# A change to a kernel

A Trainium2 kernel in Tile for eight cores. Each change is traced through the code before it is run; then its result is given, and at the end why.

## The inputs

From the reference program:

~~~python
kernel_name = 'mk_flamingo_gated_d1_seqx_r4_d6f9ee'
~~~

The reference program's inputs, by name, type and shape, before any split over the cores:

~~~text
x: bfloat16 [16, 100, 512]
ctx_512: bfloat16 [16, 361, 128]
g_xattn: bfloat16 [1]
g_ffn: bfloat16 [1]
L0_xattn_Wq: bfloat16 [512, 512]
L0_xattn_Wkv_expand: bfloat16 [1024, 128]
L0_xattn_Wout: bfloat16 [512, 512]
L0_ffn_router_w: bfloat16 [512, 8]
L0_ffn_gate_w: bfloat16 [8, 512, 1024]
L0_ffn_up_w: bfloat16 [8, 512, 1024]
L0_ffn_down_w: bfloat16 [8, 1024, 512]
~~~

## The kernel

This version passes the check below.

~~~python
from contextlib import ExitStack
from concourse import bass, libnrt, mybir
from concourse.kernels.custom_comms.operand import get_peer_info
BF = mybir.dt.bfloat16
F32 = mybir.dt.float32
AF = mybir.ActivationFunctionType
ALU = mybir.AluOpType
AX = mybir.AxisListType
T = 100
H = 512
NH = 16
HD = 32
NE = 8
NI = 1024
C = 128
GROUPS = [list(range(8))]
NEG = -1.0e30
OFF = 200
FW = 520
def input_shard_spec():
    all8 = ("core_a", "core_b", "hbm")
    return {
        "x": (all8, None, None),
        "ctx_512": (all8, None, None),
        "L0_ffn_gate_w": (all8, None, None),
        "L0_ffn_up_w": (all8, None, None),
        "L0_ffn_down_w": (all8, None, None),
    }
def kernel(tc, ins, outs):
    with ExitStack() as st:
        emit(tc, st, ins, outs[0])
def emit(tc, st, ins, out):
    nc = tc.nc
    cst = st.enter_context(tc.sbuf_pool(name="cst", bufs=1))
    wk = st.enter_context(tc.sbuf_pool(name="wk", bufs=2))
    pp_ = st.enter_context(tc.psum_pool(name="ps", bufs=2))
    BUFS = {"tp": 2, "s": 2, "mm": 2, "pr": 2}
    def ps(shape, dt, tag):
        return pp_.tile(shape, dt, name=tag, tag=tag, bufs=BUFS[tag])
    def sb(shape, dt, name):
        return cst.tile(shape, dt, name=name)
    x, ctx = ins["x"], ins["ctx_512"]
    x_sb = sb([T, 2, H], BF, "x_sb")
    ctx_sb = sb([T, 2, 128], BF, "ctx_sb")
    wq_sb = [sb([128, 2, H], BF, f"wq_sb{i}") for i in range(2)]
    wkv_sb = sb([128, 8, 128], BF, "wkv_sb")
    wo_sb = sb([128, 4, H], BF, "wo_sb")
    rw_sb = sb([128, 4, NE], BF, "rw_sb")
    g_sb = sb([128, 2], BF, "g_sb")
    gw = sb([128, 4, NI], BF, "gw")
    uw = sb([128, 4, NI], BF, "uw")
    dw = sb([128, 8, H], BF, "dw")
    wq_v = ins["L0_xattn_Wq"][:, :].rearrange("(o p) f -> p o f", p=128)
    for b in range(2):
        nc.sync.dma_start(out=x_sb[:, b, :], in_=x[b])
    for i in range(2):
        nc.sync.dma_start(out=wq_sb[i][:], in_=wq_v[:, 2 * i:2 * i + 2])
    nc.sync.dma_start(out=wkv_sb[:], in_=ins["L0_xattn_Wkv_expand"][:, :].rearrange("(p o) f -> p o f", p=128))
    nc.sync.dma_start(out=ctx_sb[:], in_=ctx[:, 0:T, :].rearrange("b p f -> p b f"))
    nc.sync.dma_start(out=wo_sb[:], in_=ins["L0_xattn_Wout"][:, :].rearrange("(o p) f -> p o f", p=128))
    nc.sync.dma_start(out=g_sb[:, 0:1], in_=ins["g_xattn"][:].unsqueeze(0).broadcast_to([128, 1]))
    nc.sync.dma_start(out=g_sb[:, 1:2], in_=ins["g_ffn"][:].unsqueeze(0).broadcast_to([128, 1]))
    nc.sync.dma_start(out=rw_sb[:], in_=ins["L0_ffn_router_w"][:, :].rearrange("(o p) f -> p o f", p=128))
    nc.sync.dma_start(out=gw[:], in_=ins["L0_ffn_gate_w"][0].rearrange("(o p) f -> p o f", p=128))
    nc.sync.dma_start(out=uw[:], in_=ins["L0_ffn_up_w"][0].rearrange("(o p) f -> p o f", p=128))
    nc.sync.dma_start(out=dw[:], in_=ins["L0_ffn_down_w"][0].rearrange("(o p) f -> p o f", p=128))
    idn = sb([128, 128], BF, "idn")
    zw = sb([128, 256], BF, "zw")
    warm = sb([128, 1], F32, "warm")
    mask1 = sb([T, 4, T], BF, "mask1")
    q_bd = [sb([128, 4, 4, T], BF, f"q_bd{b}") for b in range(2)]
    selB = sb([116, NH, T], BF, "selB")
    ltri = sb([128, 128], BF, "ltri")
    ones = sb([128, 128], BF, "ones")
    v_aug = sb([T, 2, NH, HD + 1], BF, "v_aug")
    mhalf = sb([T, 2], F32, "mhalf")
    rhsB = [sb([116, T], BF, f"rhsB{b}") for b in range(2)]
    pT = [sb([T, NH, 128], BF, f"pT{b}") for b in range(2)]
    iotaL = sb([T, 2, 8, 16], BF, "iotaL")
    iotaC = sb([128, C], BF, "iotaC")
    rank8 = sb([T, NE], F32, "rank8")
    tg = sb([128, 2], F32, "tg")
    xn = sb([T, 2, H], BF, "xn")
    xnT = sb([128, 4, 2, T], BF, "xnT")
    wqT = sb([128, 4, H], BF, "wqT")
    woT = sb([128, 4, H], BF, "woT")
    wkvT = sb([128, 8, 128], BF, "wkvT")
    ctxT = sb([128, 2, T], BF, "ctxT")
    kT = sb([128, 4, 2, T], BF, "kT")
    cm = sb([128, NE], BF, "cm")
    x2 = sb([T, 2, H], F32, "x2")
    x2b = sb([T, 2, H], BF, "x2b")
    xn2 = sb([T, 2, H], BF, "xn2")
    oh = sb([T, 2, NE], BF, "oh")
    pg = sb([T, 2], F32, "pg")
    tx = [sb([128, 2, FW], BF, f"tx{b}") for b in range(2)]
    rx = [sb([128, 2, FW], BF, f"rx{b}") for b in range(2)]
    ty = [sb([128, 2, H], BF, f"ty{b}") for b in range(2)]
    ry = [sb([128, 2, H], BF, f"ry{b}") for b in range(2)]
    fin = [[sb([T, 8, 256], BF, f"fin{b}{u}") for u in range(2)] for b in range(2)]
    selT = [sb([128, 2, T], BF, f"selT{b}") for b in range(2)]
    st.enter_context(tc.manual_schedule(engines={
        mybir.EngineType.PE, mybir.EngineType.Activation, mybir.EngineType.DVE, mybir.EngineType.Pool}))
    def copy(eng, out, in_):
        if eng == "a":
            nc.scalar.copy(out, in_)
        elif eng == "v":
            nc.vector.tensor_copy(out, in_)
        else:
            nc.gpsimd.tensor_copy(out, in_)
    def dummies(t, n, cols=128):
        for _ in range(n):
            nc.tensor.matmul(t, lhsT=zw[:, 0:t.shape[0]], rhs=zw[:, 0:cols], start=True, stop=True, skip_group_check=True)
    def run(*gens):
        gens = list(gens)
        while gens:
            for g in list(gens):
                if next(g, g) is g:
                    gens.remove(g)
    nc.vector.memset(zw[:], 0.0)
    nc.vector.memset(idn[:], 0.0)
    nc.vector.memset(selB[:], 0.0)
    nc.vector.memset(q_bd[0][:], 0.0)
    nc.vector.memset(mhalf[:], -0.5)
    nc.scalar.activation(warm[:], zw[:, 0:1], AF.Exp)
    nc.scalar.copy(q_bd[1][:].rearrange("p m j t -> p (m j t)"), zw[:, 0:1].broadcast_to([128, 16 * T]))
    nc.gpsimd.memset(mask1[:], 0.0)
    nc.gpsimd.affine_select(out=idn[:], in_=idn[:], pattern=[[-1, 128]], compare_op=ALU.not_equal, fill=1.0, base=0, channel_multiplier=1)
    nc.gpsimd.affine_select(out=selB[:], in_=selB[:], pattern=[[0, NH], [-1, T]], compare_op=ALU.not_equal, fill=1.0, base=-16, channel_multiplier=1)
    wp = ps([128, 256], F32, "pr")
    dummies(wp[:, 0:128], 30)
    nmr = [sb([T, 1], F32, f"nmr{b}") for b in range(2)]
    rs = [sb([T, 1], F32, f"rs{b}") for b in range(2)]
    mv = [sb([T, 2], F32, f"mv{b}") for b in range(2)]
    def stats(b, src):
        s_ = wk.tile([T, 6], F32, name="stats")
        nc.vector.bn_stats(s_[:], src)
        yield
        nc.vector.bn_aggr(mv[b][:], s_[:])
        yield
        nc.vector.tensor_scalar(rs[b][:], mv[b][:, 1:2], 1e-5, None, ALU.add)
        nc.gpsimd.tensor_tensor(rs[b][:], rs[b][:], mhalf[:, 0:1], ALU.pow)
        yield
    def norm_in(b):
        nc.vector.tensor_scalar(xn[:, b, :], x_sb[:, b, :], mv[b][:, 0:1], rs[b][:], ALU.subtract, ALU.mult)
    def norm_in_T(b, eng):
        tp = ps([128, 4, T], BF, "tp")
        for k in range(4):
            nc.tensor.transpose(tp[:, k, :], xn[:, b, k * 128:(k + 1) * 128], idn[0:T, 0:T])
        copy(eng, xnT[:, :, b, :], tp[:])
    def wT_group(dst, src, o, eng, tag="tp"):
        tp = ps([128, 4, 128], BF, tag)
        for k in range(4):
            nc.tensor.transpose(tp[:, k, :], src[:, k * 128:(k + 1) * 128], idn[:])
        copy(eng, dst[:, :, o * 128:(o + 1) * 128], tp[:])
    def q_proj(b, engs):
        for u in range(2):
            pq = ps([128, 2, T], F32, "mm")
            for i in range(2):
                m = 2 * u + i
                for k in range(4):
                    nc.tensor.matmul(pq[:, i, :], lhsT=wqT[:, k, m * 128:(m + 1) * 128], rhs=xnT[:, k, b, :], start=(k == 0), stop=(k == 3))
            for j in range(4):
                p0 = 32 * j
                dst = q_bd[b][p0:p0 + 32, 2 * u:2 * u + 2, j]
                if engs[u] == "a":
                    nc.scalar.mul(dst, pq[p0:p0 + 32], HD ** -0.5)
                else:
                    nc.vector.tensor_scalar(dst, pq[p0:p0 + 32], HD ** -0.5, None, ALU.mult)
            yield
    def wkv_T(hf, eng, tag="tp"):
        tp = ps([128, 4, 128], BF, tag)
        for k in range(4):
            nc.tensor.transpose(tp[:, k, :], wkv_sb[:, hf * 4 + k, :], idn[:])
        copy(eng, wkvT[:].rearrange("l m r -> l (m r)").rearrange("l (p o) -> l o p", o=8)[:, hf * 4:hf * 4 + 4, :], tp[:])
    def ctx_T(eng, tag="tp"):
        tp = ps([128, 2, T], BF, tag)
        for b in range(2):
            nc.tensor.transpose(tp[:, b, :], ctx_sb[:, b, :], idn[0:T, 0:T])
        copy(eng, ctxT[:], tp[:])
    def k_projs(engs):
        for m2 in range(2):
            k_proj(m2, engs[m2])
            yield
    def k_proj(m2, eng):
        pk = ps([128, 2, 2 * T], F32, "s")
        for i in range(2):
            nc.tensor.matmul(pk[:, i, :], lhsT=wkvT[:, 2 * m2 + i, :], rhs=ctxT[:].rearrange("p b t -> p (b t)"), start=True, stop=True)
        copy(eng, kT[:, 2 * m2:2 * m2 + 2].rearrange("p m b t -> p m (b t)"), pk[:])
    def v_proj(b, eng):
        pv = ps([T, H], F32, "mm")
        nc.tensor.matmul(pv[:], lhsT=ctxT[:, b, :], rhs=wkvT[:, 4:8, :].rearrange("p a b -> p (a b)"), start=True, stop=True)
        copy(eng, v_aug[:, b, :, 0:HD], pv[:].rearrange("p (h d) -> p h d", d=HD))
    run(stats(0, x_sb[:, 0, :]), stats(1, x_sb[:, 1, :]))
    wT_group(wqT, wq_sb[0][:, 0, :], 0, "a", "pr")
    norm_in(0)
    wT_group(wqT, wq_sb[0][:, 1, :], 1, "v", "pr")
    wT_group(wqT, wq_sb[1][:, 0, :], 2, "a", "s")
    norm_in_T(0, "v")
    wT_group(wqT, wq_sb[1][:, 1, :], 3, "v", "s")
    norm_in(1)
    wkv_T(0, "a", "tp")
    wkv_T(1, "a", "pr")
    ctx_T("v", "pr")
    nc.gpsimd.affine_select(out=selB[0:16], in_=selB[0:16], pattern=[[-1, NH], [0, T]], compare_op=ALU.not_equal, fill=1.0, base=0, channel_multiplier=1)
    nc.gpsimd.affine_select(out=mask1[:], in_=mask1[:], pattern=[[0, 4], [-1, T]], compare_op=ALU.is_ge, fill=NEG, base=0, channel_multiplier=1)
    for b in range(2):
        nc.gpsimd.memset(rhsB[b][:], 0.0)
        nc.gpsimd.affine_select(out=rhsB[b][:], in_=rhsB[b][:], pattern=[[1, T]], compare_op=ALU.is_ge, fill=NEG, base=16, channel_multiplier=-1)
    run(q_proj(0, "va"), k_projs("av"))
    norm_in_T(1, "v")
    wT_group(woT, wo_sb[:, 0, :], 0, "a")
    nc.gpsimd.memset(v_aug[:, :, :, HD:HD + 1], 1.0)
    nc.gpsimd.memset(pT[0][:, :, T:128], 0.0)
    nc.gpsimd.memset(pT[1][:, :, T:128], 0.0)
    nc.gpsimd.memset(ones[:], 1.0)
    nc.gpsimd.memset(ltri[:], 1.0)
    nc.gpsimd.affine_select(out=ltri[:], in_=ltri[:], pattern=[[1, 128]], compare_op=ALU.is_gt, fill=0.0, base=0, channel_multiplier=-1)
    nc.gpsimd.iota(rank8[:], pattern=[[-1, NE]], base=8, channel_multiplier=0, allow_small_or_imprecise_dtypes=True)
    nc.gpsimd.iota(iotaL[:], pattern=[[16, 2], [0, 8], [1, 16]], base=-OFF, channel_multiplier=0, allow_small_or_imprecise_dtypes=True)
    nc.gpsimd.iota(iotaC[:], pattern=[[1, C]], base=-OFF, channel_multiplier=0, allow_small_or_imprecise_dtypes=True)
    for b in range(2):
        nc.gpsimd.memset(tx[b][:, :, H:FW], 0.0)
        for u in range(2):
            nc.gpsimd.memset(fin[b][u][:], 0.0)
    def router_constants():
        pm = ps([128, NE], F32, "mm")
        for k in range(4):
            nc.tensor.matmul(pm[:], lhsT=ones[:], rhs=rw_sb[:, k, :], start=(k == 0), stop=(k == 3))
        nc.vector.tensor_scalar(cm[:], pm[:], -1.0 / H, None, ALU.mult)
    def exchange(dst, src, ns, stream, **kw):
        with tc.collective(replica_groups=GROUPS, shared_outs=[dst], sems=1, stream=stream) as cc:
            (recv,) = cc.sems
            inc = cc.remote_dma_broadcast_einops(dst, src, remote_sem=recv, **kw)
            cc.wait_inc(recv, inc, acquire=[dst], expected_ns=ns)
    def to_rank0(b, src):
        with tc.collective(replica_groups=GROUPS, shared_outs=[fin[b][0][:], fin[b][1][:]], sems=2, stream="f") as cc:
            for arm in tc.SwitchCoreId([mybir.EngineType.Pool], n=256):
                me = arm.logical % 8
                first = arm.logical - me
                def physical(rank):
                    p = libnrt.logical_to_physical_core_id(first + rank, arm.node_id_4, trn_type="TRN2")
                    return type(arm.pa).from_phys(p, node_id=arm.node_id_4)
                peer = get_peer_info(arm.pa, physical(0))
                for u in range(2):
                    cc.remote_dma(fin[b][u][:, me, :], src[u][:], remote_sem=cc.sems[u], pid=peer.peer_pid, routing_id=peer.peer_routing_id, dma_engine_mask=peer.peer_dma_mask)
                if me == 0:
                    n = sum(bin(get_peer_info(physical(r), physical(0)).peer_dma_mask).count("1") for r in range(8))
                    for u in range(2):
                        cc.wait_inc(cc.sems[u], n, acquire=[fin[b][u][:]], expected_ns=2500)
    negm = [sb([T, NH], BF, f"negm{b}") for b in range(2)]
    o_sb = [sb([T, NH, HD], BF, f"o_sb{b}") for b in range(2)]
    oT = [sb([128, 4, T], BF, f"oT{b}") for b in range(2)]
    x2T = [sb([128, 4, T], BF, f"x2T{b}") for b in range(2)]
    pr = [None, None]
    mx = [sb([T, 8], F32, f"mx{b}") for b in range(2)]
    sel = [sb([T, 2, 8, 16], BF, f"sel{b}") for b in range(2)]
    def s1(b, m):
        p = ps([T, 4, T], F32, "s")
        for j in range(4):
            nc.tensor.matmul(p[:, j, :], lhsT=q_bd[b][:, m, j, :], rhs=kT[:, m, b, :], start=(j == 0), stop=False, skip_group_check=True)
        nc.tensor.matmul(p[:], lhsT=idn[0:T, 0:T], rhs=mask1[:], start=False, stop=True, skip_group_check=True)
        nc.vector.tensor_reduce(negm[b][:, 4 * m:4 * m + 4], p[:], axis=AX.X, op=ALU.max, negate=True)
    def negT(b):
        tp = ps([NH, T], BF, "tp")
        nc.tensor.transpose(tp[:], negm[b][:], idn[0:T, 0:T])
        nc.vector.tensor_copy(rhsB[b][0:NH, :], tp[:])
    def s2(b, m):
        p = ps([T, 4, T], F32, "pr")
        for j in range(4):
            nc.tensor.matmul(p[:, j, :], lhsT=selB[:, 4 * m + j, :], rhs=rhsB[b][:], start=(j == 0), stop=False, skip_group_check=True)
        nc.tensor.matmul(p[:], lhsT=kT[:, m, b, :], rhs=q_bd[b][:, m], start=False, stop=True, skip_group_check=True)
        nc.scalar.activation(pT[b][:, 4 * m:4 * m + 4, 0:T], p[:], AF.Exp)
    po = {}
    def pv_mm(b, hf):
        po[hf] = ps([128, 8, HD + 1], F32, "mm")
        for i in range(8):
            h = hf * 8 + i
            nc.tensor.matmul(po[hf][:, i, :], lhsT=pT[b][:, h, :], rhs=v_aug[:, b, h, :], start=True, stop=True)
    def pv_norm(b, hf):
        rc = wk.tile([T, 8, 1], F32, name="rc")
        nc.vector.reciprocal(rc[:], po[hf][0:T, :, HD:HD + 1])
        yield
        nc.vector.tensor_tensor(o_sb[b][:, hf * 8:hf * 8 + 8, :], po[hf][0:T, :, 0:HD], rc[:].broadcast_to([T, 8, HD]), ALU.mult)
        yield
    def o_T(b):
        tp = ps([128, 4, T], BF, "tp")
        of = o_sb[b][:].rearrange("p h d -> p (h d)")
        for k in range(4):
            nc.tensor.transpose(tp[:, k, :], of[:, k * 128:(k + 1) * 128], idn[0:T, 0:T])
        nc.scalar.activation(oT[b][:], tp[:], AF.Copy, scale=tg[:, 0:1])
    def o_res(b, warmers=0):
        pr[b] = ps([T, H], F32, "s")
        dummies(pr[b][:, 0:128], warmers)
        nc.tensor.matmul(pr[b][:], lhsT=idn[0:T, 0:T], rhs=x_sb[:, b, :], start=True, stop=False)
    def o_proj(b):
        for k in range(4):
            nc.tensor.matmul(pr[b][:], lhsT=oT[b][:, k, :], rhs=woT[:, k, :], start=False, stop=(k == 3))
        nc.scalar.copy(x2b[:, b, :], pr[b][:])
    def stats2(b):
        yield from stats(b, pr[b][:])
        nc.gpsimd.tensor_scalar(nmr[b][:], mv[b][:, 0:1], rs[b][:], -1.0, ALU.mult, ALU.mult)
    def x2_T(b, warmers=0):
        tp = ps([128, 4, T], BF, "tp")
        for _ in range(warmers):
            nc.tensor.transpose(tp[:, 0, :], idn[0:T, :], idn[0:T, 0:T])
        for k in range(4):
            nc.tensor.transpose(tp[:, k, :], x2b[:, b, k * 128:(k + 1) * 128], idn[0:T, 0:T])
        nc.scalar.copy(x2T[b][:], tp[:])
    lgs = [None, None]
    def router_mm(b, warmers=0):
        lg = ps([T, 128], F32, "pr")
        dummies(lg[:], warmers)
        lg = lgs[b] = lg[:, 0:NE]
        for k in range(4):
            nc.tensor.matmul(lg, lhsT=x2T[b][:, k, :], rhs=rw_sb[:, k, :], start=(k == 0), stop=False)
            nc.tensor.matmul(lg, lhsT=x2T[b][:, k, :], rhs=cm[:], start=False, stop=(k == 3))
    def router(b):
        lg = lgs[b]
        nc.vector.max(mx[b][:], lg)
        yield
        cand = wk.tile([T, NE], F32, name="cand")
        nc.vector.scalar_tensor_tensor(cand[:], lg, mx[b][:, 0:1], rank8[:], ALU.is_equal, ALU.mult)
        yield
        mx2 = wk.tile([T, 8], F32, name="mx2")
        nc.vector.max(mx2[:], cand[:])
        yield
        nc.vector.tensor_scalar(oh[:, b, :], cand[:], mx2[:, 0:1], None, ALU.is_equal)
        yield
    def norm2(b):
        nc.scalar.activation(xn2[:, b, :], pr[b][:], AF.Identity, bias=nmr[b][:], scale=rs[b][:])
    def keep_x2(b):
        nc.scalar.copy(x2[:, b, :], pr[b][:])
    def place(b, warmers=0):
        pp = ps([T, 128], F32, "pr")
        dummies(pp[:], warmers)
        nc.tensor.matmul(pp[:, 0:NE], lhsT=ltri[0:T, 0:T], rhs=oh[:, b, :], start=True, stop=True)
        pv = wk.tile([T, NE], F32, name="pv")
        nc.vector.scalar_tensor_tensor(pv[:], oh[:, b, :], -float(OFF), pp[:, 0:NE], ALU.mult, ALU.add)
        yield
        for h in range(2):
            nc.vector.tensor_tensor(sel[b][:, h], iotaL[:, h], pv[:].unsqueeze(2).broadcast_to([T, 8, 16]), ALU.is_equal)
            yield
    def dispatch(b, warmers=0):
        sf = sel[b][:].rearrange("p h e a -> p h (e a)")
        for h in range(2):
            pd = ps([128, H], F32, "pr")
            if h == 0:
                dummies(pd[:, 0:128], warmers)
            nc.tensor.matmul(pd[:], lhsT=sf[:, h, :], rhs=xn2[:, b, :], start=True, stop=True)
            copy("av"[h], tx[b][:, h, 0:H], pd[:])
        pf = ps([128, 2], F32, "mm")
        for h in range(2):
            nc.tensor.matmul(pf[:, h:h + 1], lhsT=sf[:, h, :], rhs=ones[0:T, 0:1], start=True, stop=True)
        nc.scalar.copy(tx[b][:, :, H:H + 1], pf[:].unsqueeze(2))
        exchange(rx[b][:], tx[b][:], 2500, "d", rearrange="R (S a) h f -> S (R a) h f")
    def after(b):
        th = wk.tile([T, 1], F32, name="th")
        nc.gpsimd.tensor_scalar(th[:], mx[b][:, 0:1], rs[b][:], 0.5, ALU.mult, ALU.mult)
        nc.scalar.activation(th[:], th[:], AF.Tanh)
        nc.gpsimd.tensor_scalar(th[:], th[:], 0.5, 0.5, ALU.mult, ALU.add)
        nc.gpsimd.tensor_tensor(pg[:, b:b + 1], th[:], tg[0:T, 1:2], ALU.mult)
    def sel_T(b):
        sf = sel[b][:].rearrange("p h e a -> p h (e a)")
        tp = ps([128, 2, T], BF, "tp")
        for h in range(2):
            nc.tensor.transpose(tp[:, h, :], sf[:, h, :], idn[0:T, 0:T])
        nc.vector.tensor_copy(selT[b][:], tp[:])
    sel2 = [sb([128, 2, C], BF, f"selC{b}") for b in range(2)]
    xgT = [sb([128, 4, C], BF, f"xgT{b}") for b in range(2)]
    sT = [sb([128, 2, 128], BF, f"sT{b}") for b in range(2)]
    hT = [sb([128, 8, C], BF, f"hT{b}") for b in range(2)]
    y = [sb([C, H], BF, f"y{b}") for b in range(2)]
    def m_place(b, warmers=0):
        fl = rx[b][:, :, H]
        pp = ps([128, 128], F32, "mm")
        dummies(pp[:], warmers)
        nc.tensor.matmul(pp[:, 0:2], lhsT=ltri[:], rhs=fl, start=True, stop=False, skip_group_check=True)
        nc.tensor.matmul(pp[:, 1:2], lhsT=ones[:], rhs=rx[b][:, 0, H:H + 1], start=False, stop=True, skip_group_check=True)
        pv = wk.tile([128, 2], F32, name="pv2")
        nc.vector.scalar_tensor_tensor(pv[:], fl, -float(OFF), pp[:, 0:2], ALU.mult, ALU.add)
        yield
        for h in range(2):
            nc.vector.tensor_scalar(sel2[b][:, h, :], iotaC[:], pv[:, h:h + 1], None, ALU.is_equal)
            yield
    def m_gather(b, warmers=0):
        for u in range(2):
            xg = ps([128, 2, C], F32, "mm")
            if u == 0:
                dummies(xg[:, 0, :], warmers)
            for i in range(2):
                f = 2 * u + i
                for h in range(2):
                    nc.tensor.matmul(xg[:, i, :], lhsT=rx[b][:, h, f * 128:(f + 1) * 128], rhs=sel2[b][:, h, :], start=(h == 0), stop=(h == 1))
            copy("va"[u], xgT[b][:, 2 * u:2 * u + 2], xg[:])
    def m_selT(b):
        tp = ps([128, 2, 128], BF, "tp")
        for h in range(2):
            nc.tensor.transpose(tp[:, h, :], sel2[b][:, h, :], idn[:])
        nc.vector.tensor_copy(sT[b][:], tp[:])
    def m_up(b, q):
        tag = "s" if q == 0 else "pr"
        g_ps = ps([128, 4, C], F32, tag)
        u_ps = ps([128, 4, C], F32, tag)
        for (w, p_) in ((gw, g_ps), (uw, u_ps)):
            for i in range(4):
                it = q * 4 + i
                for f in range(4):
                    nc.tensor.matmul(p_[:, i, :], lhsT=w[:, f, it * 128:(it + 1) * 128], rhs=xgT[b][:, f, :], start=(f == 0), stop=(f == 3))
        sg = wk.tile([128, 4, C], F32, name="sg")
        nc.scalar.activation(sg[:], g_ps[:], AF.Silu)
        nc.vector.tensor_tensor(hT[b][:, q * 4:q * 4 + 4, :], sg[:], u_ps[:], ALU.mult)
    def m_down(b, u):
        cols = slice(u * 256, u * 256 + 256)
        y_ps = ps([C, 256], F32, "mm")
        for it in range(8):
            nc.tensor.matmul(y_ps[:], lhsT=hT[b][:, it, :], rhs=dw[:, it, cols], start=(it == 0), stop=(it == 7))
        copy("va"[u], y[b][:, cols], y_ps[:])
    def m_return(b, u):
        cols = slice(u * 256, u * 256 + 256)
        for h in range(2):
            pe = ps([128, 256], F32, "s" if u == 0 else "pr")
            nc.tensor.matmul(pe[:], lhsT=sT[b][:, h, :], rhs=y[b][:, cols], start=True, stop=True)
            copy("av"[h], ty[b][:, h, cols], pe[:])
        if u == 1:
            exchange(ry[b][:], ty[b][:], 2500, "r", rearrange="R (S a) h f -> S (R a) h f")
    def m_unsort(b, warmers=0):
        z = []
        for u in range(2):
            cols = slice(u * 256, u * 256 + 256)
            pz = ps([T, 256], F32, "mm")
            if u == 0:
                dummies(pz[:, 0:128], warmers)
            for h in range(2):
                nc.tensor.matmul(pz[:], lhsT=selT[b][:, h, :], rhs=ry[b][:, h, cols], start=(h == 0), stop=(h == 1))
            z.append(wk.tile([T, 256], BF, name=f"z{u}"))
            nc.vector.scalar_tensor_tensor(z[u][:], pz[:], pg[:, b:b + 1], x2[:, b, cols], ALU.mult, ALU.add)
        to_rank0(b, z)
        for u in range(2):
            nc.sync.dma_start(out=out[:, :, u * 256:u * 256 + 256].rearrange("(r b) t f -> b t r f", b=2)[b], in_=fin[b][u][:])
    q1 = q_proj(1, "aa")
    s1(0, 0)
    s1(0, 1)
    next(q1)
    s1(0, 2)
    run(q1)
    s1(0, 3)
    wT_group(woT, wo_sb[:, 1, :], 1, "a")
    v_proj(0, "a")
    negT(0)
    s1(1, 0)
    s2(0, 0)
    s1(1, 1)
    s2(0, 1)
    s1(1, 2)
    s2(0, 2)
    s1(1, 3)
    s2(0, 3)
    nc.scalar.activation(tg[:], g_sb[:], AF.Tanh)
    pv_mm(0, 0)
    pv_mm(0, 1)
    negT(1)
    run(pv_norm(0, 0), pv_norm(0, 1))
    s2(1, 0)
    wT_group(woT, wo_sb[:, 2, :], 2, "v")
    s2(1, 1)
    wT_group(woT, wo_sb[:, 3, :], 3, "v")
    o_T(0)
    v_proj(1, "a")
    s2(1, 2)
    s2(1, 3)
    nc.scalar.activation(warm[0:T, :], x_sb[:, 0, 0:1], AF.Silu)
    o_res(0)
    o_proj(0)
    router_constants()
    run(stats2(0))
    pv_mm(1, 0)
    pv_mm(1, 1)
    x2_T(0, 8)
    router_mm(0, 8)
    run(router(0), pv_norm(1, 0), pv_norm(1, 1))
    norm2(0)
    keep_x2(0)
    o_T(1)
    o_res(1)
    run(place(0, 4))
    o_proj(1)
    dispatch(0)
    run(stats2(1))
    x2_T(1, 4)
    router_mm(1, 8)
    norm2(1)
    run(router(1))
    keep_x2(1)
    after(0)
    sel_T(0)
    run(place(1, 8), m_place(0, 8))
    m_gather(0, 8)
    dispatch(1)
    after(1)
    m_up(0, 0)
    m_selT(0)
    sel_T(1)
    run(m_place(1))
    m_up(0, 1)
    m_gather(1)
    m_down(0, 0)
    m_selT(1)
    m_down(0, 1)
    m_return(0, 0)
    m_return(0, 1)
    m_up(1, 0)
    m_unsort(0)
    m_up(1, 1)
    m_down(1, 0)
    m_down(1, 1)
    m_return(1, 0)
    m_return(1, 1)
    m_unsort(1, 24)
~~~

## The check

Each version is built for the chip and then run in the instruction-level simulator with its race detector on. The run must end, and the outputs must be finite and agree with the reference within bounds. A version can fail by a data race, a semaphore race, a deadlock, NaN or inf, wrong values, a read of memory that it has not written, or a refusal by the build. The simulator fills memory that was never written with NaN and refuses most reads of bytes that still belong to an earlier tile. Tile gives a tile its slot at its first write; tiles of one tag take their slots in the order in which the code first writes them, while other ready work may be reordered; a deadlock over slots is found when the kernel is built. The race detector takes semaphore waits and drains, with what follows from them, as order. Queue order serves between TensorE's matmuls and transposes, except in the row-tile case below; on another engine it does not order a compute instruction's write after an earlier compute instruction's read, whatever the distance. It also counts as data races, when nothing orders them, two engines on one PSUM bank and 32-partition quadrant, reads included; two matmuls from different row tiles of one tiling mode into one bank and quadrant; and two Pool instructions in which different Q7 cores both read or both write the same 16 partitions, the cores being counted from each operand's start partition. A wait on an engine's compute instruction covers its earlier compute instructions. Most reads of SBUF or PSUM bytes last written under another tensor's name are refused, padding included.

## Change 1, to the kernel above

~~~diff
--- before.py
+++ after.py
@@ -73,7 +73,6 @@
     ltri = sb([128, 128], BF, "ltri")
     ones = sb([128, 128], BF, "ones")
     v_aug = sb([T, 2, NH, HD + 1], BF, "v_aug")
-    mhalf = sb([T, 2], F32, "mhalf")
     rhsB = [sb([116, T], BF, f"rhsB{b}") for b in range(2)]
     pT = [sb([T, NH, 128], BF, f"pT{b}") for b in range(2)]
     iotaL = sb([T, 2, 8, 16], BF, "iotaL")
@@ -89,7 +88,6 @@
     kT = sb([128, 4, 2, T], BF, "kT")
     cm = sb([128, NE], BF, "cm")
     x2 = sb([T, 2, H], F32, "x2")
-    x2b = sb([T, 2, H], BF, "x2b")
     xn2 = sb([T, 2, H], BF, "xn2")
     oh = sb([T, 2, NE], BF, "oh")
     pg = sb([T, 2], F32, "pg")
@@ -121,7 +119,6 @@
     nc.vector.memset(idn[:], 0.0)
     nc.vector.memset(selB[:], 0.0)
     nc.vector.memset(q_bd[0][:], 0.0)
-    nc.vector.memset(mhalf[:], -0.5)
     nc.scalar.activation(warm[:], zw[:, 0:1], AF.Exp)
     nc.scalar.copy(q_bd[1][:].rearrange("p m j t -> p (m j t)"), zw[:, 0:1].broadcast_to([128, 16 * T]))
     nc.gpsimd.memset(mask1[:], 0.0)
@@ -138,8 +135,7 @@
         yield
         nc.vector.bn_aggr(mv[b][:], s_[:])
         yield
-        nc.vector.tensor_scalar(rs[b][:], mv[b][:, 1:2], 1e-5, None, ALU.add)
-        nc.gpsimd.tensor_tensor(rs[b][:], rs[b][:], mhalf[:, 0:1], ALU.pow)
+        nc.gpsimd.tensor_scalar(rs[b][:], mv[b][:, 1:2], 1e-5, -0.5, ALU.add, ALU.pow)
         yield
     def norm_in(b):
         nc.vector.tensor_scalar(xn[:, b, :], x_sb[:, b, :], mv[b][:, 0:1], rs[b][:], ALU.subtract, ALU.mult)
@@ -187,10 +183,12 @@
         for i in range(2):
             nc.tensor.matmul(pk[:, i, :], lhsT=wkvT[:, 2 * m2 + i, :], rhs=ctxT[:].rearrange("p b t -> p (b t)"), start=True, stop=True)
         copy(eng, kT[:, 2 * m2:2 * m2 + 2].rearrange("p m b t -> p m (b t)"), pk[:])
-    def v_proj(b, eng):
-        pv = ps([T, H], F32, "mm")
-        nc.tensor.matmul(pv[:], lhsT=ctxT[:, b, :], rhs=wkvT[:, 4:8, :].rearrange("p a b -> p (a b)"), start=True, stop=True)
-        copy(eng, v_aug[:, b, :, 0:HD], pv[:].rearrange("p (h d) -> p h d", d=HD))
+    vp = {}
+    def v_mm(b):
+        vp[b] = ps([T, H], F32, "mm")
+        nc.tensor.matmul(vp[b][:], lhsT=ctxT[:, b, :], rhs=wkvT[:, 4:8, :].rearrange("p a b -> p (a b)"), start=True, stop=True)
+    def v_copy(b, eng):
+        copy(eng, v_aug[:, b, :, 0:HD], vp[b][:].rearrange("p (h d) -> p h d", d=HD))
     run(stats(0, x_sb[:, 0, :]), stats(1, x_sb[:, 1, :]))
     wT_group(wqT, wq_sb[0][:, 0, :], 0, "a", "pr")
     norm_in(0)
@@ -209,7 +207,6 @@
         nc.gpsimd.affine_select(out=rhsB[b][:], in_=rhsB[b][:], pattern=[[1, T]], compare_op=ALU.is_ge, fill=NEG, base=16, channel_multiplier=-1)
     run(q_proj(0, "va"), k_projs("av"))
     norm_in_T(1, "v")
-    wT_group(woT, wo_sb[:, 0, :], 0, "a")
     nc.gpsimd.memset(v_aug[:, :, :, HD:HD + 1], 1.0)
     nc.gpsimd.memset(pT[0][:, :, T:128], 0.0)
     nc.gpsimd.memset(pT[1][:, :, T:128], 0.0)
@@ -255,12 +252,14 @@
     pr = [None, None]
     mx = [sb([T, 8], F32, f"mx{b}") for b in range(2)]
     sel = [sb([T, 2, 8, 16], BF, f"sel{b}") for b in range(2)]
-    def s1(b, m):
-        p = ps([T, 4, T], F32, "s")
+    s1p = {}
+    def s1_mm(b, m):
+        p = s1p[b, m] = ps([T, 4, T], F32, "s")
         for j in range(4):
             nc.tensor.matmul(p[:, j, :], lhsT=q_bd[b][:, m, j, :], rhs=kT[:, m, b, :], start=(j == 0), stop=False, skip_group_check=True)
         nc.tensor.matmul(p[:], lhsT=idn[0:T, 0:T], rhs=mask1[:], start=False, stop=True, skip_group_check=True)
-        nc.vector.tensor_reduce(negm[b][:, 4 * m:4 * m + 4], p[:], axis=AX.X, op=ALU.max, negate=True)
+    def s1_max(b, m):
+        nc.vector.tensor_reduce(negm[b][:, 4 * m:4 * m + 4], s1p[b, m][:], axis=AX.X, op=ALU.max, negate=True)
     def negT(b):
         tp = ps([NH, T], BF, "tp")
         nc.tensor.transpose(tp[:], negm[b][:], idn[0:T, 0:T])
@@ -296,20 +295,19 @@
     def o_proj(b):
         for k in range(4):
             nc.tensor.matmul(pr[b][:], lhsT=oT[b][:, k, :], rhs=woT[:, k, :], start=False, stop=(k == 3))
-        nc.scalar.copy(x2b[:, b, :], pr[b][:])
     def stats2(b):
         yield from stats(b, pr[b][:])
         nc.gpsimd.tensor_scalar(nmr[b][:], mv[b][:, 0:1], rs[b][:], -1.0, ALU.mult, ALU.mult)
-    def x2_T(b, warmers=0):
-        tp = ps([128, 4, T], BF, "tp")
-        for _ in range(warmers):
-            nc.tensor.transpose(tp[:, 0, :], idn[0:T, :], idn[0:T, 0:T])
-        for k in range(4):
-            nc.tensor.transpose(tp[:, k, :], x2b[:, b, k * 128:(k + 1) * 128], idn[0:T, 0:T])
+    def x2_T(b):
+        tp = ps([128, 4, T], F32, "pr")
+        for o in range(4):
+            nc.tensor.matmul(tp[:, o, :], lhsT=x_sb[:, b, o * 128:(o + 1) * 128], rhs=idn[0:T, 0:T], start=True, stop=False)
+            for k in range(4):
+                nc.tensor.matmul(tp[:, o, :], lhsT=woT[:, k, o * 128:(o + 1) * 128], rhs=oT[b][:, k, :], start=False, stop=(k == 3))
         nc.scalar.copy(x2T[b][:], tp[:])
     lgs = [None, None]
     def router_mm(b, warmers=0):
-        lg = ps([T, 128], F32, "pr")
+        lg = ps([T, 128], F32, "tp")
         dummies(lg[:], warmers)
         lg = lgs[b] = lg[:, 0:NE]
         for k in range(4):
@@ -332,7 +330,7 @@
     def keep_x2(b):
         nc.scalar.copy(x2[:, b, :], pr[b][:])
     def place(b, warmers=0):
-        pp = ps([T, 128], F32, "pr")
+        pp = ps([T, 128], F32, "tp")
         dummies(pp[:], warmers)
         nc.tensor.matmul(pp[:, 0:NE], lhsT=ltri[0:T, 0:T], rhs=oh[:, b, :], start=True, stop=True)
         pv = wk.tile([T, NE], F32, name="pv")
@@ -439,66 +437,78 @@
         for u in range(2):
             nc.sync.dma_start(out=out[:, :, u * 256:u * 256 + 256].rearrange("(r b) t f -> b t r f", b=2)[b], in_=fin[b][u][:])
     q1 = q_proj(1, "aa")
-    s1(0, 0)
-    s1(0, 1)
+    s1_mm(0, 0)
+    s1_max(0, 0)
+    s1_mm(0, 1)
+    s1_max(0, 1)
     next(q1)
-    s1(0, 2)
+    s1_mm(0, 2)
+    s1_max(0, 2)
     run(q1)
-    s1(0, 3)
-    wT_group(woT, wo_sb[:, 1, :], 1, "a")
-    v_proj(0, "a")
+    s1_mm(0, 3)
+    s1_max(0, 3)
+    v_mm(0)
+    s1_mm(1, 0)
     negT(0)
-    s1(1, 0)
+    v_copy(0, "v")
     s2(0, 0)
-    s1(1, 1)
+    s1_mm(1, 1)
     s2(0, 1)
-    s1(1, 2)
     s2(0, 2)
-    s1(1, 3)
     s2(0, 3)
-    nc.scalar.activation(tg[:], g_sb[:], AF.Tanh)
+    s1_max(1, 0)
+    s1_max(1, 1)
+    wT_group(woT, wo_sb[:, 2, :], 2, "v")
+    wT_group(woT, wo_sb[:, 3, :], 3, "v")
+    s1_mm(1, 2)
     pv_mm(0, 0)
     pv_mm(0, 1)
+    run(pv_norm(0, 0), pv_norm(0, 1))
+    nc.scalar.activation(tg[:], g_sb[:], AF.Tanh)
+    wT_group(woT, wo_sb[:, 0, :], 0, "a")
+    wT_group(woT, wo_sb[:, 1, :], 1, "a")
+    s1_mm(1, 3)
+    s1_max(1, 2)
+    s1_max(1, 3)
+    o_T(0)
+    v_mm(1)
+    v_copy(1, "a")
+    x2_T(0)
+    o_res(0)
+    o_proj(0)
     negT(1)
-    run(pv_norm(0, 0), pv_norm(0, 1))
+    router_constants()
     s2(1, 0)
-    wT_group(woT, wo_sb[:, 2, :], 2, "v")
+    router_mm(0)
+    run(stats2(0))
     s2(1, 1)
-    wT_group(woT, wo_sb[:, 3, :], 3, "v")
-    o_T(0)
-    v_proj(1, "a")
+    run(router(0))
     s2(1, 2)
     s2(1, 3)
+    norm2(0)
+    run(place(0))
     nc.scalar.activation(warm[0:T, :], x_sb[:, 0, 0:1], AF.Silu)
-    o_res(0)
-    o_proj(0)
-    router_constants()
-    run(stats2(0))
     pv_mm(1, 0)
     pv_mm(1, 1)
-    x2_T(0, 8)
-    router_mm(0, 8)
-    run(router(0), pv_norm(1, 0), pv_norm(1, 1))
-    norm2(0)
+    dispatch(0)
+    run(pv_norm(1, 0), pv_norm(1, 1))
     keep_x2(0)
     o_T(1)
+    x2_T(1)
     o_res(1)
-    run(place(0, 4))
     o_proj(1)
-    dispatch(0)
+    router_mm(1, 4)
     run(stats2(1))
-    x2_T(1, 4)
-    router_mm(1, 8)
+    run(router(1))
     norm2(1)
-    run(router(1))
     keep_x2(1)
+    run(m_place(0), place(1, 8))
+    m_gather(0, 4)
+    dispatch(1)
     after(0)
-    sel_T(0)
-    run(place(1, 8), m_place(0, 8))
-    m_gather(0, 8)
-    dispatch(1)
     after(1)
     m_up(0, 0)
+    sel_T(0)
     m_selT(0)
     sel_T(1)
     run(m_place(1))
~~~

### Trace

1. Diff in order, no judgement.
   - `mhalf` and `x2b` go, with the `mhalf` memset.
   - `stats`: one Pool `tensor_scalar` (add 1e-5, pow -0.5) writes `rs[b]` from `mv[b]`, replacing a DVE add and a Pool pow.
   - `v_proj` splits into `v_mm` (tag mm) and `v_copy`. `s1` splits into `s1_mm` (tag s) and `s1_max`.
   - `woT` group 0 moves later.
   - `o_proj` loses its `x2b` copy. `x2_T` becomes matmuls into an F32 tile of tag pr.
   - `router_mm` and `place` move from tag pr to tag tp.
   - The main sequence is reordered, down to `sel_T(0)` and `after(0)`.

2. Removed names. `mhalf` was read only in `stats`, and `x2b` only in `o_proj` and the old `x2_T`. Every reader goes in the same diff, so neither name dangles.

3. The new `stats` line: `nc.gpsimd.tensor_scalar(rs[b][:], mv[b][:, 1:2], 1e-5, -0.5, ALU.add, ALU.pow)`. Both operands are SBUF, and the Trainium skill only bars Pool from PSUM. The value is (var+1e-5)^-0.5, as before. Can the second write of `rs[b]` in `stats2` overtake DVE's read in `norm_in`? The access crosses engines on one tile, so Tile emits the wait. The following `nmr` instruction on Pool reads `rs` from partition 0, so each Q7 core reads its own partitions; the skill's stale-read warning concerns partitions that a different core wrote.

4. `x2_T` arithmetic. For each o, `lhsT=x_sb[:, b, o*128:...]` is [100,128] and `rhs=idn[0:T,0:T]` is [100,100], giving x transposed, [128,100]. Then k=0..3 add `woT[:, k, o-block]`ᵀ·`oT[b][:, k, :]`. `o_proj` sums the same product with the operands exchanged, so the result is x2 transposed. The old path rounded to bf16 once in `x2b`; the new one rounds once in the copy to `x2T`.
   The tile takes 4·100·4 = 1600 bytes, under 2048. At o=1 `start=True` clears the bank's bits. Does that damage o=0? Its group is closed, and the skill says only bits clear, not data. At o=3 the same holds.

5. Who writes `woT` before `x2_T(0)`? Groups 2 and 3 come after `s1_max(1, 1)`, and 0 and 1 after the `tg` tanh. All four precede `o_T(0)` and `x2_T(0)`. `oT[0]` comes from `o_T(0)`, one line group earlier, and it reads the already written `tg`.

6. Tag s, in first-write order: (0,0), (0,1), (0,2), (0,3), (1,0), (1,1), (1,2), (1,3), pr[0], pr[1], then `m_up(0,0)`.
   - (1,0) needs `s1_max(0,2)` and (1,1) needs `s1_max(0,3)`; both are earlier.
   - (1,2) needs `s1_max(1,0)`, issued on DVE before the two `woT` copies.
   - (1,3) needs `s1_max(1,1)`; pr[0] needs `s1_max(1,2)`; pr[1] needs `s1_max(1,3)`. All are issued earlier.
   - `m_up(0,0)` takes pr[0] and pr[1], whose last readers are `keep_x2(0)` and `keep_x2(1)`, before it.
   `run(q1)` precedes `s1_mm(1,0)`, so `q_bd[1]` is complete.

7. Tag pr: s2(0,0..3), x2_T(0), s2(1,0), s2(1,1), s2(1,2), s2(1,3), pd0, pd1, x2_T(1), then `dispatch(1)`. `s2(1,1)` reuses the bank of x2_T(0), freed by ACT's copy to `x2T[0]`, issued before ACT's exponentials for batch 1. `x2_T(1)` reuses pd0's bank, freed by the ACT copy in `dispatch(0)`. Every release lies earlier in code order.

8. Tag tp: norm_in_T(1), negT(0), wT2, wT3, wT0, wT1, o_T(0), negT(1), lg0, place0, o_T(1), lg1, place1, sel_T(0). lg0 waits on o_T(0)'s ACT read, place0 on negT(1)'s copy, o_T(1) on `router(0)`, lg1 on place0's DVE read, place1 on o_T(1)'s read, sel_T(0) on `router(1)`. An F32 [100,128] tile is 512 bytes per partition. With `warmers=0` only columns 0:8 are written, and only those are read.

9. Tag mm: pq0, pq1, vp0, po(0,0), po(0,1), vp1, pm, po(1,0), po(1,1), pf0, m_place(0). po(0,1) needs `v_copy(0, "v")`, which DVE has after the `negT(0)` copy. pf0 needs po(1,0) released, but `run(pv_norm(1, 0), pv_norm(1, 1))` is written after `dispatch(0)`. Is that a cycle? PE stops at pf0's first matmul. DVE before that point holds the pd1 copy, whose matmul precedes pf0 on PE. Then come the reciprocals and products, which need only po(1,0) and po(1,1), already computed. Neither waits on pf0, ACT's copy of pf, or Pool's exchange. DVE drains, the bank frees, and pf0 goes on. This is a stall, not a cycle. The name `po[hf]` still holds batch 1's tiles there. m_place(0) then takes the bank of po(1,1), freed by `pv_norm(1, 1)`.

10. Other cross-engine waits. `router_mm(0)` needs `cm`, from `router_constants()` just before, and `x2T[0]`. `norm2(0)` needs `nmr` and `rs` from `stats2(0)`, issued earlier. `stats2(1)` on Pool stands behind the first exchange, whose inputs never depend on batch 1's norm. `after(0)` now stands behind the second exchange on Pool; that exchange needs `dispatch(1)`, issued before `after(0)`'s ACT tanh. No core's send hangs on a later receive.

11. PSUM collisions. pr[b] is read by DVE `bn_stats` and by ACT `norm2`, ordered through `bn_aggr` and Pool. `keep_x2` follows `norm2` on ACT. `vp0` now has DVE as its only reader. x2_T's tile has ACT only, and lg and place tiles have DVE only. The Pool ones column in `v_aug` and DVE's columns 0:32 are disjoint and written before `pv_mm`.

12. Weighing. No read precedes its writer, the mathematics is unchanged, and slot order closes on every tag. The riskiest new access is pf0's first write into po(1,0)'s bank before `pv_norm(1,0)` in code order; DVE's independence from pf0 closes it. The forecast is that the check passes.

Verdict before the run: it passes the check (chance of passing: 83 in 100).

### Result

The version was refused by the build.

~~~text
AssertionError: tensor_scalar on nc.gpsimd: op0=add and op1=pow must each be one of bypass, add, subtract, mult, max, min, is_equal, is_gt, is_ge, is_le, is_lt, the Pool engine's TENSOR_SCALAR op set (neuron-cc: NCC_IXCG966 "Instruction engine check failed (Pool)"; a bit-vector op pair is a Vector-engine-only form there, NCC_IBIR766). not_equal and the bit-vector ops run on nc.vector.tensor_scalar; divide, pow, mod and abs_max on neither engine's tensor_scalar
~~~

## Trying a fix

The message refuses a Pool `tensor_scalar` with op0=add and op1=pow: `pow` is outside Pool's TENSOR_SCALAR set, and `nc.vector.tensor_scalar` does not take it either. Change 1 set this off in `stats`, where one line computes `rs[b]` from `mv[b][:, 1:2]` with 1e-5 and -0.5. The other Pool `tensor_scalar` calls use only `mult` and `add`, so they need nothing. A repair has to supply the power by another instruction form. The kernel that passes takes it with a Pool `tensor_tensor`, whose exponent is a tensor holding -0.5, after a DVE add. The change removed that tensor, `mhalf`, and its memset, so both must return with the two instructions. Changing the engine alone would meet the same refusal, and another function for the root would alter the arithmetic.

~~~diff
--- before.py
+++ after.py
@@ -74,4 +74,5 @@
     ones = sb([128, 128], BF, "ones")
     v_aug = sb([T, 2, NH, HD + 1], BF, "v_aug")
+    mhalf = sb([T, 2], F32, "mhalf")
     rhsB = [sb([116, T], BF, f"rhsB{b}") for b in range(2)]
     pT = [sb([T, NH, 128], BF, f"pT{b}") for b in range(2)]
@@ -120,4 +121,5 @@
     nc.vector.memset(selB[:], 0.0)
     nc.vector.memset(q_bd[0][:], 0.0)
+    nc.vector.memset(mhalf[:], -0.5)
     nc.scalar.activation(warm[:], zw[:, 0:1], AF.Exp)
     nc.scalar.copy(q_bd[1][:].rearrange("p m j t -> p (m j t)"), zw[:, 0:1].broadcast_to([128, 16 * T]))
@@ -136,5 +138,6 @@
         nc.vector.bn_aggr(mv[b][:], s_[:])
         yield
-        nc.gpsimd.tensor_scalar(rs[b][:], mv[b][:, 1:2], 1e-5, -0.5, ALU.add, ALU.pow)
+        nc.vector.tensor_scalar(rs[b][:], mv[b][:, 1:2], 1e-5, None, ALU.add)
+        nc.gpsimd.tensor_tensor(rs[b][:], rs[b][:], mhalf[:, 0:1], ALU.pow)
         yield
     def norm_in(b):
~~~

Both instructions and the exponent tile are those of the kernel that passes, so the refusal goes. `mhalf` holds 8 bytes per partition and is written before its first read. The refusal may have hidden a second fault in the reordered sequence. The likeliest place is `pf` in `dispatch(0)`, which waits for the bank of `po(1,0)` although `pv_norm(1, 0)` is written later. DVE reaches that release without waiting for `pf`, so a pass is expected. Chance of passing: 82 in 100.

The patched version passed the check.

The run confirms that the refusal is gone and that the reordered sequence, late release of the bank of `po(1,0)` included, passes the check; the patched version was not run on a chip. The patch cures the fault. It gives up the single fused Pool instruction: the add of 1e-5 is back on DVE, and `mhalf` stays. Keeping that add on Pool, as a `tensor_scalar` with `ALU.add` alone, was not tried.

## Why change 1 failed

An ALU op is accepted per instruction form and engine, not per engine alone. The set for Pool's `tensor_scalar` comes from the message; that `tensor_tensor` takes pow there is shown by the kernel that passes. Operand memory, shapes and order play no part in it. Before the change, the power ran as a two-tensor instruction whose exponent was read from a tile, a form that the build accepts, and Pool's `tensor_scalar` lines in `stats2` and `after` kept to multiplication and addition.

On a chip. The build refuses this version, so no program exists and nothing reaches a chip.

The trace in hindsight. Step 3 went wrong. It quoted the very line, checked the operand memory ("Both operands are SBUF"), the value and the order of accesses, but never asked whether `ALU.pow` is an op that Pool's `tensor_scalar` takes. In the code before the change, pow stood only in `tensor_tensor`, with a tile of -0.5 built for that purpose. A memset tile kept just to hold an exponent hinted that the immediate form was not available. The exact op list is printed only in the message. Step 12's forecast of a pass fell with step 3.

Step 7's list leaves out the earlier tiles of pr: the warm-up tile, two `wT_group` calls, `wkv_T(1)` and `ctx_T`. The lists of the other tags leave out early tiles too. Step 2 counts `o_proj` among the readers of `x2b`, but `o_proj` only wrote it; the old `x2_T` alone read it. Those slips do not touch the refusal. The patched version keeps the reordering and passes, which agrees with step 9's finding that the late release is no cycle.

To carry over. When a change fuses two ops into one `tensor_scalar` or moves an op to another instruction form, check each ALU op against the set that this instruction takes on that engine: pow in a Pool `tensor_tensor` does not make pow legal in `tensor_scalar`.
